# A change to a kernel

A Trainium2 kernel in raw Bass. Each change is traced through the code before it is run; then its result is given, and at the end why.

## The inputs

From the reference program:

~~~python
kernel_name = 'mk_gnn_resnorm_d1_gnn_r32_179265'
_drawn_inputs = setup_inputs
def setup_inputs(seed: int=0):
    np.random.seed(seed)
    _w = jnp.asarray
    def _rec_inputs():
        import jax
        import jax.numpy as jnp
        _gk = jax.random.key(seed)
        x = -0.0003713 + 1 * jax.random.normal(jax.random.fold_in(_gk, 1), (3125, 128), jnp.float32)
        src = jax.random.randint(jax.random.fold_in(_gk, 2), (50000,), 0, 3125, jnp.int32)
        dst = jax.random.randint(jax.random.fold_in(_gk, 3), (50000,), 0, 3125, jnp.int32)
        _o = jnp.argsort(dst, stable=True)
        src = src[_o]
        dst = dst[_o]
        return (x, src, dst)
    x, src, dst = _rec_inputs()
    def _L0_gnn_setup():
        import jax, jax.numpy as jnp
        import numpy as np
        N_NODES = 3125
        N_EDGES = 18750
        H = 128
        NUM_STEPS = 5
        key = jax.random.key(seed)
        ks = jax.random.split(key, 8)
        s = 0.05
        return {'x': jax.random.normal(ks[0], (N_NODES, H), dtype=jnp.float32), 'edge_index': jax.random.randint(ks[1], (2, N_EDGES), 0, N_NODES, dtype=jnp.int64), 'W_msg': jax.random.normal(ks[2], (H, H), dtype=jnp.float32) * s, 'b_msg': jax.random.normal(ks[3], (H,), dtype=jnp.float32) * s, 'W_ih': jax.random.normal(ks[4], (3 * H, H), dtype=jnp.float32) * s, 'W_hh': jax.random.normal(ks[5], (3 * H, H), dtype=jnp.float32) * s, 'b_ih': jax.random.normal(ks[6], (3 * H,), dtype=jnp.float32) * s, 'b_hh': jax.random.normal(ks[7], (3 * H,), dtype=jnp.float32) * s}
    _L0_gnn_all = _L0_gnn_setup()
    _L0_gnn_in = {k: v for k, v in _L0_gnn_all.items() if k in ('W_msg', 'b_msg', 'W_ih', 'W_hh', 'b_ih', 'b_hh')}
    del _L0_gnn_all
    return {'x': x, 'src': src, 'dst': dst, 'L0_gnn_W_msg': _L0_gnn_in['W_msg'], 'L0_gnn_b_msg': _L0_gnn_in['b_msg'], 'L0_gnn_W_ih': _L0_gnn_in['W_ih'], 'L0_gnn_W_hh': _L0_gnn_in['W_hh'], 'L0_gnn_b_ih': _L0_gnn_in['b_ih'], 'L0_gnn_b_hh': _L0_gnn_in['b_hh']}
def setup_inputs(seed=0):
    import zlib
    import numpy as np
    out = dict(_drawn_inputs(seed))
    spreads = {}
    factors = {}
    for name, (base, spread) in spreads.items():
        noise = np.random.default_rng([zlib.crc32(name.encode()), seed]).standard_normal(out[name].shape)
        drawn = base * np.exp(spread * noise) if base else spread * noise
        out[name] = jnp.asarray(drawn.astype(out[name].dtype))
    for name, factor in factors.items():
        out[name] = (out[name] * factor).astype(out[name].dtype)
    return out
~~~

## The kernel

This version passes the check below. Parts that the changes do not touch are left out, as marked.

~~~python
from contextlib import ExitStack
import concourse.bass as bass
from concourse import mybir
ALU = mybir.AluOpType
ACT = mybir.ActivationFunctionType
F32 = mybir.dt.float32
F32R = mybir.dt.float32r
BF16 = mybir.dt.bfloat16
I32 = mybir.dt.int32
U8 = mybir.dt.uint8
P = 128
H = 128
STEPS = 5
EPS = 1e-5
ROUND = 1.5 * 2.0 ** 23
GROUP = 16
RANGES = P // GROUP
PLANES = 3
WIN = 320
HALF = 64
REPEAT = 128
BANKS = 8
BANK = 512
COLS = 5
KEYS = 6
HIGH, LOW = 6, 22
DUP = 2
LEGS = 7
HOTS = 3
STAGED = 8
LATE = 4
SLOTS = 10
LINE = 32
LOG_256 = 5.545177444479562
R_BANK, Z_BANK, IN_BANK, HN_BANK = 0, 1, 2, 7
AGG_BANKS = (4, 5)
MSG_BANKS = (3, 6)
COUNT_BANKS = (6, 7)
LATE_BANK = 6
W_BANKS = (6, 5)
X_BANKS = (3, 2)
SLOT_BANKS = (0, 1, 7)
KEY_BANKS = (6, 0)
MSG_BANKS_FIRST = (4, 5)
ROWS_BANK, SUM_BANK = 0, 3
SOONER = 4
SPREAD_AT, USE_AT = 7, 9
STORED_TOO = (0, 3)
GATES_AT = 6
GATES_AT_END = 4
BY_ACT = (2, 5, 8, 11)
def gnn_kernel(nc, x, src, dst, w_msg, b_msg, w_ih, w_hh, b_ih, b_hh, out):
    N = x.shape[0]
    E = src.shape[0]
    KT = -(-N // P)
    GT = P // GROUP
    TAIL = N - (KT - 1) * P
    GLAST = -(-TAIL // GROUP)
    KLAST = GLAST * GROUP
    PT = GT // 2
    FULL_PAIRS = (KT - 1) * PT
    PAIRS = KT * PT
    NP = (KT - 1) * P + KLAST
    LW = NP // LEGS
    CW = -(-NP // (PLANES * RANGES * 4)) * 4
    WORDS = RANGES * CW
    WIDE = (LEGS - 1) * LW
    DR = 125
    DW = E // DR
    UNITS = -(-KT // 2)
    PIECES = UNITS
    FB = NP // BANKS
    SIDES = 2
    assert (KT - 1) % 2 == 0 and LW * LEGS == NP <= PLANES * WORDS and LW <= BANK and LW % 2 == 0
    assert CW == HIGH * LOW and LOW % DUP == 0
    assert DR * DW == E and 2 * KLAST == P and WIN > 2 * REPEAT and WIN == 2 * P + HALF and 2 * HALF == P
    assert PAIRS <= P and GLAST == PT and FB * BANKS == NP
    with ExitStack() as ctx:
        def sb(name, shape, dt):
            return ctx.enter_context(nc.sbuf_tensor(name, shape, dt))
        def sem(name):
            return ctx.enter_context(nc.semaphore(name))
        def lines(size):
            return -(-size // LINE) * LINE
        ARENA = lines(nc.sbuf_base)
        end = [0]
        def at(name, shape, dt, offset):
            size = 1 if dt == U8 else 2 if dt == BF16 else 4
            for n in shape[1:]:
                size *= n
            end[0] = max(end[0], offset + lines(size))
            return nc.alloc_sbuf_tensor_at(name, shape, dt, offset=ARENA + offset)
        class Row:
            def __init__(self, offset):
                self.offset = offset
            def next(self, name, shape, dt):
                size = 2 if dt == BF16 else 4
                for n in shape[1:]:
                    size *= n
                tensor = at(name, shape, dt, self.offset)
                self.offset += lines(size)
                return tensor
        kept = Row(0)
        A = kept.next("A", [P, KT, WORDS], I32)
        A_bytes = A[:, :, :].rearrange("p k w -> p (k w)").bitcast(U8).rearrange(
            "p (k w b) -> p k w b", k=KT, b=4)
        parts = kept.next("parts", [P, KT, 2, H], F32R)
        parts_f32 = parts[:, :, :, :].rearrange("p k t h -> p (k t h)").bitcast(F32).rearrange(
            "p (k t h) -> p k t h", k=KT, t=2)
        y = kept.next("y", [P, KT, H], F32)
        AT_WORK = kept.offset
        counting = Row(AT_WORK)
        spread = counting.next("spread", [P, 2, WIDE], F32R)
        stage = counting.next("stage", [P, STAGED, 2, CW], I32)
        AT_HOTS = counting.offset
        iota_high = counting.next("iota_high", [P, HIGH, DUP], BF16)[:, :, :]
        iota_low = counting.next("iota_low", [P, LOW], BF16)[:, :]
        iota_key = counting.next("iota_key", [P, P, KEYS], BF16)[:, :, :]
        hot_key = counting.next("hot_key", [P, HOTS, P, KEYS], BF16)
        hot_row = counting.next("hot_row", [P, HOTS, COLS, CW], BF16)
        hot_high = counting.next("hot_high", [P, 2, PT * COLS, HIGH, DUP], BF16)
        hot_low = counting.next("hot_low", [P, 2, PT * COLS, LOW], BF16)
        keyT = counting.next("keyT", [P, PAIRS, KEYS], BF16)
        highT = counting.next("highT", [P, PAIRS * COLS, DUP], BF16)
        lowT = counting.next("lowT", [P, PAIRS * COLS, DUP], BF16)
        valT = counting.next("valT", [P, PAIRS * COLS, DUP], BF16)
        late = at("late", [P, LATE, LW], F32R, AT_HOTS)
        assert LATE * LW * 4 <= counting.offset - AT_HOTS
        later = Row(AT_WORK)
        ring = later.next("ring", [P, SLOTS, 2, LW], F32R)
        def work(name):
            return later.next(name, [P, LW], F32)[:, :]
        gate_r, pre_n, cand = work("gate_r"), work("pre_n"), work("cand")
        diff = pre_n
        gate_z = [work("gate_z0"), work("gate_z1")]
        agg = [work("agg0"), work("agg1")]
        apart = Row(max(later.offset, counting.offset))
        AT_FIRST = apart.offset
        first = apart.next("first", [P, NP], F32)
        msg32_later = apart.next("msg32_later", [P, 2, 2, H], F32)
        msg32_first = at("msg32_first", [P, 2, 2, H], F32, AT_FIRST)
# ... lines 142 to 166 left out
        def gen(name, n, dt=F32):
            return general.next(name, [P, n], dt)[:, :]
# ... lines 169 to 175 left out
        hT = sb("hT", [P, NP], F32)
        ident = sb("ident", [P, P], F32)
        wT = sb("wT", [P, 7, P], F32)
# ... lines 179 to 181 left out
        PS = ctx.enter_context(nc.psum_tensor("PS", [P, BANKS, BANK], F32))
        bih = small[:, 0:3]
        bhh = small[:, 3:6]
# ... lines 185 to 192 left out
        before = small[0:PAIRS, 17:19]
# ... lines 194 to 203 left out
        flag = small[0:1, 33:34].bitcast(I32)
        def span(flat, b):
            return flat[:, b * LW:(b + 1) * LW]
        def segments(lo, hi):
            found = []
            while lo < hi:
                a, w = divmod(lo, WORDS)
                n = min(hi - lo, WORDS - w)
                found.append((a, w, w + n, lo))
                lo += n
            return found
        def width(u):
            return min(2, KT - 2 * u)
        def tiles_of(u):
            return slice(2 * u, 2 * u + width(u))
        dst_in, w_in, b_in, x_in = sem("dst_in"), sem("w_in"), sem("b_in"), [sem("x_in0"), sem("x_in1")]
        tail_zeroed, zeroed, consts_made, keys_zeroed, lines_made = (
            sem(n) for n in ("tail_zeroed", "zeroed", "consts_made", "keys_zeroed", "lines_made"))
        prep_chain = sem("prep_chain")
        below_made, rows_counted, rows_set, rows_in, starts_set = (
            sem(n) for n in ("below_made", "rows_counted", "rows_set", "rows_in", "starts_set"))
        src_in, win_dst_in = sem("src_in"), sem("win_dst_in")
        planes_made, planes_kept, keys_kept, factors_made = (
            sem(n) for n in ("planes_made", "planes_kept", "keys_kept", "factors_made"))
        slots_made, slots_turned, slots_kept = sem("slots_made"), sem("slots_turned"), sem("slots_kept")
        distance_made, matched_made, repeats_made, matched_summed, flag_set = (
            sem(n) for n in ("distance_made", "matched_made", "repeats_made", "matched_summed", "flag_set"))
        w_turned, w_kept, x_turned, x_kept = (sem(n) for n in ("w_turned", "w_kept", "x_turned", "x_kept"))
        hots_ready, counted, count_kept = sem("hots_ready"), sem("counted"), sem("count_kept")
        stored = [sem("stored0"), sem("stored1")]
        stored_too = [sem("stored_too0"), sem("stored_too1")]
        spread_made, spread_used, late_made, late_used = (
            sem(n) for n in ("spread_made", "spread_used", "late_made", "late_used"))
        first_made, kept_by_act, kept_by_dve = (sem(n) for n in ("first_made", "kept_by_act", "kept_by_dve"))
        h_ready, msg_made, msg32_ready, high_ready, parts_ready = (
            sem(n) for n in ("h_ready", "msg_made", "msg32_ready", "high_ready", "parts_ready"))
        made_by_pool, made_by_act, ring_used = sem("made_by_pool"), sem("made_by_act"), sem("ring_used")
        agg_made, agg_kept, rz_made, n_made, rz_ready, n_half, pre_ready, cand_ready, d_made, zd_made = (
            sem(n) for n in ("agg_made", "agg_kept", "rz_made", "n_made", "rz_ready", "n_half", "pre_ready",
                             "cand_ready", "d_made", "zd_made"))
        out_turned, y_made, stats_made, quad_made, std_made, rstd_made, res_made, out_stored, out_stored_too = (
            sem(n) for n in ("out_turned", "y_made", "stats_made", "quad_made", "std_made", "rstd_made", "res_made",
                             "out_stored", "out_stored_too"))
        gs_src_in, gs_idle, gs_consts, gs_rows, gs_msg_made, gs_msg_kept, gs_msg_stored = (
            sem(n) for n in ("gs_src_in", "gs_idle", "gs_consts", "gs_rows", "gs_msg_made", "gs_msg_kept", "gs_msg_stored"))
        gs_index, gs_edges_in, gs_hot, gs_used, gs_summed, gs_agg_kept = (
            sem(n) for n in ("gs_index", "gs_edges_in", "gs_hot", "gs_used", "gs_summed", "gs_agg_kept"))
        gs_gates_made, gs_rz_ready, gs_half, gs_pre_ready, gs_cand_ready, gs_d_made, gs_zd_made = (
            sem(n) for n in ("gs_gates_made", "gs_rz_ready", "gs_half", "gs_pre_ready", "gs_cand_ready", "gs_d_made",
                             "gs_zd_made"))
        messages = nc.dram_tensor("messages", (N, H), F32, kind="Internal").ap()
        MU = -(-KT // 4)
        dst_2d = dst.rearrange("(a b) -> a b", b=DW)
        src_2d = src.rearrange("(a b) -> a b", b=DW)
        def by_tile(nodes, tiles, a, z):
            return nodes[a * P:z * P, :].rearrange("(k p) h -> p k h", p=P), tiles[:, a:z, :]
        def last_tile(nodes, tiles):
            return nodes[(KT - 1) * P:N, :], tiles[0:TAIL, KT - 1, :]
        COLS_OF = ((0, 1, 2), (2, 3, 4))
        def sides(p):
            return range(2 if p < FULL_PAIRS else 1)
        PLANE_AT, LOW_AT, HIGH_AT, KEY_AT = range(4)
        def placing(p, side):
            k, q = divmod(p, PT)
            row = side * P // 2 + q * GROUP
            return (A[row:row + GROUP, k, :].rearrange("c (r w) -> c r w", r=RANGES),
                    stage[:, p % STAGED, side % len(sides(p)), :])
        def landed(k):
            return 16 * (GT - len(STORED_TOO)) * (k // 2 + 1)
        def landed_too(k):
            return 16 * len(STORED_TOO) * (k // 2 + 1)
        SPREADS = tuple(segments(0, WIDE))
        SPREAD_FOR = tuple(max(i for i, s in enumerate(SPREADS) if s[3] < (j + 1) * LW) + 1 for j in range(LEGS - 1))
        ITEMS = tuple((k, j) for k in range(KT) for j in range(LEGS - 1))
        def items_until(p):
            return max(0, p - USE_AT) * (LEGS - 1) // PT
        CASTS = tuple((k, i) for k in range(KT) for i in range(len(SPREADS)))
        def casts_until(p):
            k, n = divmod(max(0, p - SPREAD_AT), PT)
            return len(SPREADS) * k + min(n, len(SPREADS))
        EARLY = 8
        BEFORE_GATES = 3
        IN_FIRST = {2: (0,), 4: (1, 2), 6: (3, 4)}
        AT_PIECE = {7: (10,), 8: (11,), 9: (12,)}
        AT_PIECE_FIRST = {1: (5,), 2: (6,), 3: (7,), 6: (8, 9), 7: (10,), 8: (11,), 9: (12,)}
        def leg_of(p):
            return min(p, NP - 1) // LW
        def unit_needs(u):
            return leg_of(2 * P * (u + 1) - 1) + 1
        def late_units(t):
            return range(5 if t == 1 else EARLY + 2, UNITS)
        SEQUENCE = tuple((t, b, e) for t in range(1, STEPS) for b in range(LEGS) for e in range(PIECES))
        SLOT_OF = {at_piece: n for n, at_piece in enumerate(SEQUENCE)}
        MADE, USED = {}, {}
# ... lines 298 to 309 left out
        def slot_free(at_piece):
            n = SLOT_OF[at_piece]
            return USED[SEQUENCE[n - SLOTS]] if n >= SLOTS else None
        def expansions(at_piece):
            t, b, e = at_piece
            for a, w, z, lo in segments(b * LW, (b + 1) * LW):
                o = lo - b * LW
                yield (ring[:, SLOT_OF[at_piece] % SLOTS, 0:width(e), o:o + z - w],
                       A_bytes[:, tiles_of(e), w:z, a])
        ENDS = [0] + [min((b + 1) * LW // P, KT) for b in range(LEGS - 1)] + [KT]
        QUADS = tuple(range(ENDS[b], ENDS[b + 1]) for b in range(LEGS))
        RES_DONE = tuple(ENDS[1:])
        assert all(len(q) <= 4 for q in QUADS)
        def rows(k):
            return KLAST if k == KT - 1 else P
        def msg32(t, i):
            buffer = msg32_first if t == 0 else msg32_later
            return buffer[:, (t * UNITS + i) % 2, :, :]
        def msg_bank(t, i):
            return (MSG_BANKS_FIRST if t == 0 else MSG_BANKS)[(t * UNITS + i) % 2]
        block = ctx.enter_context(nc.Block())
        @block.sync
        def _(sp):
            with nc.allow_non_contiguous_dma(reason="the first edge of each row, 125 numbers"):
                sp.dma_start(first_dst, dst_2d[:, 0:1]).then_inc(dst_in, 16)
            for a, z in ((0, 6), (6, 12)):
                nodes, tiles = by_tile(x, y, a, z)
                sp.dma_start(tiles, nodes).then_inc(x_in[0], 16)
            sp.wait_ge(rows_in, 32)
            for a, z in ((12, 18), (18, KT - 1)):
                nodes, tiles = by_tile(x, y, a, z)
                sp.dma_start(tiles, nodes).then_inc(x_in[1], 16)
            sp.wait_ge(tail_zeroed, 1)
            nodes, tile = last_tile(x, y)
            sp.dma_start(tile, nodes).then_inc(x_in[1], 16)
            sp.wait_ge(flag_set, 1)
            fast = sp.value_load(flag, min_val=0, max_val=1)
            with sp.If(fast == 1):
                for p in range(PAIRS):
                    k, q = divmod(p, PT)
                    sp.wait_ge(count_kept, p + 1)
                    for side in range(1 if q in STORED_TOO else 2):
                        to, data = placing(p, side)
                        sp.dma_start(to, data).then_inc(stored[k % 2], 16)
            with sp.Else():
                sp.dma_start(g_dst[0:DR, :], dst_2d).then_inc(gs_src_in, 16)
                sp.dma_start(g_src[0:DR, :], src_2d).then_inc(gs_src_in, 16)
                with sp.Fori(0, STEPS) as t:
                    sp.wait_ge(gs_msg_kept, t * MU + (MU + 1))
                    nodes, tiles = by_tile(messages, g_msg, 0, KT - 1)
                    sp.dma_start(nodes, tiles).then_inc(gs_msg_stored, 16)
                    nodes, tile = last_tile(messages, g_msg)
                    sp.dma_start(nodes, tile).then_inc(gs_msg_stored, 16)
                sp.wait_ge(gs_msg_stored, 32 * STEPS + 16)
            for b in range(LEGS):
                tiles = QUADS[b]
                sp.wait_ge(res_made, RES_DONE[b])
                nodes, places = by_tile(out, y, tiles[0], min(tiles[-1] + 1, KT - 1))
                sp.dma_start(nodes, places).then_inc(out_stored, 16)
            sp.wait_ge(out_stored, 16 * LEGS)
        @block.gpsimd
        def _(pool):
            nc.gpsimd.iota(thr_row[0:DR, :, :].rearrange("p s (k q) -> p s k q", q=PT),
                           pattern=[[P // 2, SIDES], [P, KT], [GROUP, PT]], base=0, channel_multiplier=0,
                           allow_small_or_imprecise_dtypes=True)
            nc.gpsimd.iota(pair_no, pattern=[[0, 1]], base=0, channel_multiplier=1)
            nc.gpsimd.iota(pair_place, pattern=[[0, 1]], base=0, channel_multiplier=GROUP,
                           allow_small_or_imprecise_dtypes=True)
            nc.gpsimd.memset(ones, 1.0).then_inc(consts_made, 1)
            nc.gpsimd.memset(ident[:, :], 0.0).then_inc(zeroed, 1)
# ... lines 380 to 397 left out
            nc.gpsimd.iota(iota_key.rearrange("p m c -> p (m c)"), pattern=[[1, P], [0, KEYS]], base=1,
                           channel_multiplier=0, allow_small_or_imprecise_dtypes=True).then_inc(lines_made, 1)
            pool.wait_ge(starts_set, 1)
            for data, to, landed_in in ((src_2d, win_src, src_in), (dst_2d, win_dst, win_dst_in)):
# ... lines 402 to 425 left out
                def hold_wait(n):
                    pool.wait_ge(gs_idle, n)
                    nc.gpsimd.tensor_tensor(g_idle[:, 1:2], g_idle[:, 0:1], g_idle[:, 0:1], ALU.add).then_inc(gs_idle, 1)
# ... lines 429 to 440 left out
        def _(pe):
            def message(t, u):
                n_before = t * UNITS + u
                if t > 0:
                    pe.wait_ge(h_ready, (t - 1) * LEGS + unit_needs(u))
                else:
                    pe.wait_ge(x_kept, u // 2 + 1)
                if n_before >= 2:
                    pe.wait_ge(msg32_ready, n_before - 1)
                for k in range(2 * u, 2 * u + width(u)):
                    for side in range(2 if k == KT - 1 else 1):
                        n = rows(k)
                        mm = pe.matmul(PS[side * n:(side + 1) * n, msg_bank(t, u), k % 2 * H:(k % 2 + 1) * H],
                                       hT[:, k * P:k * P + n], wT[:, 6, :], start=True, stop=True)
                mm.then_inc(msg_made, 1)
            def turn_nodes(i):
                if i >= 2:
                    pe.wait_ge(x_kept, i - 1)
                for k in range(4 * i, min(4 * i + 4, KT)):
                    n = rows(k)
                    mm = pe.transpose(PS[:, X_BANKS[i % 2], (k % 4) * P:(k % 4) * P + n], y[0:n, k, :], ident[0:n, 0:n])
                mm.then_inc(x_turned, 1)
            def turn_back(g):
                if g >= 2:
                    pe.wait_ge(y_made, g - 1)
                for n, k in enumerate(QUADS[g]):
                    mm = pe.transpose(PS[0:rows(k), MSG_BANKS[g % 2], n * P:(n + 1) * P],
                                      hT[:, k * P:k * P + rows(k)], ident[:, :])
                mm.then_inc(out_turned, 1)
# ... lines 470 to 485 left out
            for i, slots in enumerate((plane, low, high, key)):
# ... lines 487 to 496 left out
                mm.then_inc(slots_turned, 1)
            pe.wait_ge(x_kept, 3)
            pe.wait_ge(matched_made, 1)
            pe.wait_ge(repeats_made, 1)
# ... lines 501 to 507 left out
            with pe.If(fast == 1):
                def count(p):
                    if p >= 2:
                        pe.wait_ge(count_kept, p - 1)
                    pe.wait_ge(hots_ready, p + 1)
                    for side in sides(p):
                        for n, c in enumerate(COLS_OF[side]):
                            mm = pe.matmul(PS[:, COUNT_BANKS[p % 2], side * CW:(side + 1) * CW],
                                           hot_key[:, p % HOTS, :, 3 * side + n], hot_row[:, p % HOTS, c, :],
                                           start=(n == 0), stop=(n == 2))
                    mm.then_inc(counted, 1)
                def both_parts(k, bank, moving):
                    last = 1 if k == KT - 1 else 2
                    for part in range(last):
                        mm = pe.matmul(PS[:, bank, 0:LW], parts[:, k, part, :], moving, start=(k == 0 and part == 0),
                                       stop=(k == KT - 1), skip_group_check=True)
                    return mm
                def wide(k, j):
                    if j == 0:
                        pe.wait_ge(parts_ready, k // 2 + 1)
                    if (k, MSG_BANKS_FIRST[0]) == (0, j):
                        pe.wait_ge(msg32_ready, UNITS)
                    pe.wait_ge(spread_made, k * len(SPREADS) + SPREAD_FOR[j])
                    return both_parts(k, j, spread[:, k % 2, j * LW:(j + 1) * LW])
                def last_leg(k):
                    pe.wait_ge(late_made, k + 1)
                    return both_parts(k, LATE_BANK, late[:, k % LATE, :])
                for p in range(PAIRS):
                    count(p)
                    if 3 + p < -(-KT // 4):
                        turn_nodes(3 + p)
                    if SOONER + p < UNITS:
                        message(0, SOONER + p)
                    for k, j in ITEMS[items_until(p):items_until(p + 1)]:
                        wide(k, j).then_inc(spread_used, 1)
                pe.wait_ge(count_kept, PAIRS)
                to_do = ITEMS[items_until(PAIRS):]
                whole = [(k, j) for k, j in to_do if k == KT - 2]
                for k, j in to_do:
                    if k < KT - 2:
                        wide(k, j).then_inc(spread_used, 1)
                for k in range(KT - 2):
                    last_leg(k).then_inc(late_used, 1)
                for k, j in whole:
                    wide(k, j).then_inc(spread_used, 1)
# ... lines 553 to 556 left out
                def gates(t, b, units=()):
                    done = t * LEGS + b
                    hb = span(hT[:, :], b)
                    gb = agg[b % 2]
                    if t == 0:
                        gb = span(first[:, :], b)
                        if b == 0:
                            pe.wait_ge(kept_by_act, 2)
                            pe.wait_ge(kept_by_dve, 1)
                        elif b == 1:
                            pe.wait_ge(kept_by_act, 4)
                            pe.wait_ge(kept_by_dve, 3)
                    else:
                        pe.wait_ge(agg_kept, done - LEGS + 1)
                    if done:
                        pe.wait_ge(rz_ready, done)
                    for g, bank in enumerate((R_BANK, Z_BANK)):
                        pe.matmul(PS[:, bank, 0:LW], wT[:, 3 + g, :], hb, start=True, stop=False)
                        mm = pe.matmul(PS[:, bank, 0:LW], wT[:, g, :], gb, start=False, stop=True)
                    mm.then_inc(rz_made, 1)
                    for u in units:
                        message(t + 1, u)
                    if done:
                        pe.wait_ge(pre_ready, done)
                    pe.matmul(PS[:, HN_BANK, 0:LW], wT[:, 5, :], hb, start=True, stop=True)
                    pe.matmul(PS[:, IN_BANK, 0:LW], wT[:, 2, :], gb, start=True, stop=True).then_inc(n_made, 1)
                for b in range(LEGS):
                    gates(0, b, IN_FIRST.get(b, ()))
                def product(t, b, e):
                    at_piece = (t, b, e)
                    pe.wait_ge(*MADE[at_piece])
                    for k in range(2 * e, 2 * e + width(e)):
                        last = 1 if k == KT - 1 else 2
                        for part in range(last):
                            mm = pe.matmul(PS[:, AGG_BANKS[(t * LEGS + b) % 2], 0:LW], parts[:, k, part, :],
                                           ring[:, SLOT_OF[at_piece] % SLOTS, k % 2, :],
                                           start=(k == 0 and part == 0), stop=(k == KT - 1))
                    mm.then_inc(USED[at_piece][0], 1)
                def step(t):
                    last = t == STEPS - 1
                    for b in range(LEGS):
                        banks_used = (t - 1) * LEGS + b
                        if banks_used >= 2:
                            pe.wait_ge(agg_kept, banks_used - 1)
                        for e in range(PIECES):
                            if b == 0:
                                for u in (AT_PIECE_FIRST if t == 1 else AT_PIECE).get(e, ()):
                                    message(t, u)
                                pe.wait_ge(parts_ready, t * UNITS + e + 1)
                            if b > 0 and e == (GATES_AT_END if b == LEGS - 1 and not last else GATES_AT):
                                gates(t, b - 1)
                                if last and b >= 2:
                                    pe.wait_ge(h_ready, t * LEGS + b - 1)
                                    turn_back(b - 2)
                            product(t, b, e)
                            if b == LEGS - 1 and not last and 1 <= e <= EARLY:
                                message(t + 1, e - 1)
                    if not last:
                        message(t + 1, EARLY)
                        message(t + 1, EARLY + 1)
                    gates(t, LEGS - 1)
# ... lines 618 to 622 left out
            with pe.Else():
                for i in range(3, -(-KT // 4)):
                    turn_nodes(i)
                pe.wait_ge(x_kept, -(-KT // 4))
                pe.wait_ge(gs_consts, 1)
                pe.wait_ge(h_ready, BANKS)
                with pe.Fori(0, STEPS) as t:
# ... lines 630 to 652 left out
                    for b in range(BANKS):
# ... lines 654 to 658 left out
                        pe.matmul(PS[:, 4, 0:FB], wT[:, 5, :], hb, start=True, stop=True)
                        pe.matmul(PS[:, 5, 0:FB], wT[:, 2, :], gb, start=True, stop=True).then_inc(gs_gates_made, 1)
                pe.wait_ge(h_ready, STEPS * BANKS + BANKS)
                for g in range(LEGS):
                    turn_back(g)
        @block.scalar
        def _(act):
# ... lines 666 to 670 left out
            with nc.allow_non_contiguous_dma(reason="biases to partitions, 384 numbers each"):
                act.dma_start(bih, b_ih.rearrange("(g p) -> p g", p=P)).then_inc(b_in, 16)
                act.dma_start(bhh, b_hh.rearrange("(g p) -> p g", p=P)).then_inc(b_in, 16)
            act.wait_ge(w_turned, 1)
            nc.scalar.activation(wT[:, 0:4, :], PS[:, W_BANKS[0], :].rearrange("p (g h) -> p g h", g=4), ACT.Copy)
            nc.scalar.activation(wT[:, 4:7, :], PS[:, W_BANKS[1], 0:3 * P].rearrange("p (g h) -> p g h", g=3),
                                 ACT.Copy).then_inc(w_kept, 1)
            def keep_nodes(i):
                lo, hi = 4 * i * P, min(4 * (i + 1) * P, NP)
                act.wait_ge(x_turned, i + 1)
                nc.scalar.activation(hT[:, lo:hi], PS[:, X_BANKS[i % 2], 0:hi - lo], ACT.Copy).then_inc(x_kept, 1)
            def high_part(t, u):
                act.wait_ge(msg32_ready, t * UNITS + u + 1)
                if width(u) == 2:
                    nc.scalar.activation(parts[:, 2 * u:2 * u + 2, 0, :], msg32(t, u), ACT.Copy).then_inc(high_ready, 1)
                else:
                    nc.scalar.activation(parts[0:KLAST, KT - 1, 0, :], msg32(t, u)[0:KLAST, 0, :], ACT.Copy)
                    nc.scalar.activation(parts[KLAST:P, KT - 1, 1, :], msg32(t, u)[KLAST:P, 0, :],
                                         ACT.Copy).then_inc(high_ready, 1)
            def deviation(groups):
                for g in groups:
                    a, z = QUADS[g][0], QUADS[g][-1] + 1
                    act.wait_ge(quad_made, g + 1)
                    if z == KT:
                        nc.scalar.activation(std[0:KLAST, z - 1, 0:1], mv[0:KLAST, z - 1, 1:2], ACT.Sqrt, bias=eps[0:KLAST, :])
                        z -= 1
                    nc.scalar.activation(std[:, a:z, 0], mv[:, a:z, 1], ACT.Sqrt, bias=eps).then_inc(std_made, 1)
# ... lines 698 to 701 left out
            act.wait_ge(planes_made, 1)
            nc.scalar.activation(plane[0:PAIRS, :, :], whole_plane[0:PAIRS, :, :], ACT.Copy).then_inc(planes_kept, 1)
            def turned(bank):
                return PS[:, bank, 0:COLS * PAIRS].rearrange("p (c n) -> p n c", c=COLS)
            def twice(i):
                return turned(SLOT_BANKS[i]).unsqueeze(3).to_broadcast([P, PAIRS, COLS, DUP])
            def by_pair(kept):
                return kept[:, :, :].rearrange("p (n c) d -> p n c d", c=COLS)
            act.wait_ge(slots_turned, PLANE_AT + 1)
            nc.scalar.activation(by_pair(valT), twice(PLANE_AT), ACT.Exp, scale=LOG_256).then_inc(slots_kept, 1)
            act.wait_ge(slots_turned, LOW_AT + 1)
            nc.scalar.activation(by_pair(lowT), twice(LOW_AT), ACT.Copy).then_inc(slots_kept, 1)
            act.wait_ge(slots_turned, HIGH_AT + 1)
            nc.scalar.activation(by_pair(highT), twice(HIGH_AT), ACT.Copy).then_inc(slots_kept, 1)
            act.wait_ge(consts_made, 3)
            act.wait_ge(slots_made, KEY_AT)
# ... lines 718 to 722 left out
            act.wait_ge(slots_turned, KEY_AT + 1)
            nc.scalar.activation(keyT[:, :, 0:2], turned(KEY_BANKS[0])[:, :, 0:2], ACT.Copy)
            nc.scalar.activation(keyT[0:HALF, :, 2], turned(KEY_BANKS[0])[0:HALF, :, 2], ACT.Copy).then_inc(slots_kept, 1)
            act.wait_ge(flag_set, 1)
            fast = act.value_load(flag, min_val=0, max_val=1)
            with act.If(fast == 1):
                def keep_count(p):
                    k, q = divmod(p, PT)
                    if k >= 2 and q == 0:
                        act.wait_ge(stored[k % 2], landed(k - 2))
                        act.wait_ge(stored_too[k % 2], landed_too(k - 2))
                    act.wait_ge(counted, p + 1)
                    n = len(sides(p))
                    nc.scalar.activation(stage[:, p % STAGED, 0:n, :],
                                         PS[:, COUNT_BANKS[p % 2], 0:n * CW].rearrange("p (s w) -> p s w", s=n),
                                         ACT.Copy).then_inc(count_kept, 1)
                def spread_bytes(k, i):
                    a, w, z, lo = SPREADS[i]
                    if i == 0:
                        act.wait_ge(stored[k % 2], landed(k))
                        act.wait_ge(stored_too[k % 2], landed_too(k))
                        if k >= 2:
                            act.wait_ge(spread_used, (LEGS - 1) * (k - 1))
                    nc.scalar.activation(spread[:, k % 2, lo:lo + z - w], A_bytes[:, k, w:z, a], ACT.Copy).then_inc(spread_made, 1)
                for p in range(PAIRS):
                    keep_count(p)
                    if 3 + p < -(-KT // 4):
                        keep_nodes(3 + p)
                    if 1 <= p < 1 + UNITS - SOONER:
                        high_part(0, SOONER + p - 1)
                    for k, i in CASTS[casts_until(p):casts_until(p + 1)]:
                        spread_bytes(k, i)
                for k, i in CASTS[casts_until(PAIRS):]:
                    spread_bytes(k, i)
                for bank in (0, 2, 3, 5):
                    act.wait_ge(first_made, bank + 1)
                    nc.scalar.activation(first[:, bank * LW:(bank + 1) * LW], PS[:, bank, 0:LW], ACT.Copy).then_inc(kept_by_act, 1)
                def keep_agg(t, b):
                    done = (t - 1) * LEGS + b
                    act.wait_ge(agg_made, done + 1)
                    if b >= 2 or t >= 2:
                        act.wait_ge(n_made, done + LEGS - 1)
                    nc.scalar.activation(agg[b % 2], PS[:, AGG_BANKS[(t * LEGS + b) % 2], 0:LW], ACT.Copy).then_inc(agg_kept, 1)
                def sigmoids(t, b):
                    done = t * LEGS + b
                    act.wait_ge(rz_made, done + 1)
                    if done:
                        act.wait_ge(n_half, done)
                    nc.scalar.activation(gate_r, PS[:, R_BANK, 0:LW], ACT.Sigmoid, bias=brz[:, 0:1])
                    if done >= 2:
                        act.wait_ge(zd_made, done - 1)
                    nc.scalar.activation(gate_z[done % 2], PS[:, Z_BANK, 0:LW], ACT.Sigmoid, bias=brz[:, 1:2]).then_inc(rz_ready, 1)
                def candidate(t, b):
                    done = t * LEGS + b
                    act.wait_ge(pre_ready, done + 1)
                    if done:
                        act.wait_ge(h_ready, done)
                    nc.scalar.activation(cand, pre_n, ACT.Tanh, bias=bih[:, 2:3]).then_inc(cand_ready, 1)
                def expand(t, b, e):
                    at_piece = (t, b, e)
                    if slot_free(at_piece):
                        act.wait_ge(*slot_free(at_piece))
                    for to, data in expansions(at_piece):
                        last = nc.scalar.activation(to, data, ACT.Copy)
                    last.then_inc(made_by_act, 1)
# ... lines 788 to 838 left out
            with act.Else():
# ... lines 840 to 842 left out
                with act.Fori(0, STEPS) as t:
# ... lines 844 to 846 left out
                    for b in range(BANKS):
# ... lines 848 to 850 left out
                        act.wait_ge(gs_pre_ready, t * BANKS + (b + 1))
                        nc.scalar.activation(cand[:, 0:FB], pre_n[:, 0:FB], ACT.Tanh, bias=bih[:, 2:3]).then_inc(gs_cand_ready, 1)
                deviation(range(LEGS))
            act.wait_ge(res_made, KT)
            nodes, tile = last_tile(out, y)
            act.dma_start(nodes, tile).then_inc(out_stored_too, 16)
            act.wait_ge(out_stored_too, 16)
        @block.vector
        def _(dve):
            order = [0]
            def link(ins):
                order[0] += 1
                ins.then_inc(prep_chain, 1)
                dve.wait_ge(prep_chain, order[0])
            def message(t, u):
                w = width(u)
                n_before = t * UNITS + u
                dve.wait_ge(msg_made, n_before + 1)
                if n_before >= 2:
                    dve.wait_ge(parts_ready, n_before - 1)
                nc.vector.tensor_tensor(msg32(t, u)[:, 0:w, :],
                                        PS[:, msg_bank(t, u), 0:w * H].rearrange("p (k h) -> p k h", k=w),
                                        bmsg[:, :].unsqueeze(1).to_broadcast([P, w, H]),
                                        ALU.add).then_inc(msg32_ready, 1)
            def low_part(t, u):
                dve.wait_ge(high_ready, t * UNITS + u + 1)
                if width(u) == 2:
                    nc.vector.tensor_tensor(parts[:, 2 * u:2 * u + 2, 1, :], msg32(t, u),
                                            parts_f32[:, 2 * u:2 * u + 2, 0, :], ALU.subtract).then_inc(parts_ready, 1)
                else:
                    nc.vector.tensor_tensor(parts[KLAST:P, KT - 1, 0, :], msg32(t, u)[KLAST:P, 0, :],
                                            parts_f32[KLAST:P, KT - 1, 1, :], ALU.subtract).then_inc(parts_ready, 1)
            def both(t, units):
                for u in units:
                    if u == units[0]:
                        message(t, u)
                    if u < units[-1]:
                        message(t, u + 1)
                    low_part(t, u)
# ... lines 890 to 944 left out
            dve.wait_ge(src_in, 32)
            nc.vector.tensor_scalar(planes, nodes, -(WORDS - 1) / 2, 1.0 / WORDS, ALU.add, ALU.mult).then_inc(planes_made, 1)
            dve.wait_ge(planes_made, 1)
            link(nc.vector.scalar_tensor_tensor(out=words, in0=planes, scalar=-float(WORDS), in1=nodes, op0=ALU.mult, op1=ALU.add))
# ... lines 949 to 965 left out
            def pairs_of(k):
                return slice(k * PT * COLS, (k + 1) * PT * COLS)
            def high_and_low(k):
                nc.vector.tensor_tensor(hot_high[:, k % 2, :, :, :],
                                        iota_high.unsqueeze(1).to_broadcast([P, PT * COLS, HIGH, DUP]),
                                        highT[:, pairs_of(k), :].unsqueeze(2).to_broadcast([P, PT * COLS, HIGH, DUP]),
                                        ALU.is_equal).then_inc(factors_made, 1)
                nc.vector.tensor_tensor(hot_low[:, k % 2, :, :].rearrange("p n (b d) -> p n b d", d=DUP),
                                        iota_low.rearrange("p (b d) -> p b d", d=DUP).unsqueeze(1).to_broadcast([P, PT * COLS, LOW // DUP, DUP]),
                                        lowT[:, pairs_of(k), :].unsqueeze(2).to_broadcast([P, PT * COLS, LOW // DUP, DUP]),
                                        ALU.is_equal).then_inc(factors_made, 1)
            def high_times_value(k):
                dve.wait_ge(factors_made, 3 * k + 1)
                nc.vector.tensor_tensor(hot_high[:, k % 2, :, :, :], hot_high[:, k % 2, :, :, :],
                                        valT[:, pairs_of(k), :].unsqueeze(2).to_broadcast([P, PT * COLS, HIGH, DUP]),
                                        ALU.mult).then_inc(factors_made, 1)
# ... lines 982 to 997 left out
            with dve.If(fast == 1):
                def one_hots(p):
# ... lines 1000 to 1009 left out
                    nc.vector.tensor_tensor(
                        hot_row[:, p % HOTS, 0:n, :].rearrange("p c (a b d) -> p c a b d", a=HIGH, d=DUP),
                        highs.unsqueeze(3).to_broadcast([P, n, HIGH, LOW // DUP, DUP]),
                        lows.unsqueeze(2).to_broadcast([P, n, HIGH, LOW // DUP, DUP]), ALU.mult).then_inc(hots_ready, 1)
                    if k + 1 < KT and q == HOTS - 1:
                        high_and_low(k + 1)
                    if k + 1 < KT and q == PT - 1:
                        high_times_value(k + 1)
                for p in range(PAIRS):
# ... lines 1019 to 1024 left out
                for k in range(KT):
                    dve.wait_ge(stored[k % 2], landed(k))
                    dve.wait_ge(stored_too[k % 2], landed_too(k))
                    if k >= LATE:
                        dve.wait_ge(late_used, k - LATE + 1)
                    a, w, z, lo = segments(WIDE, NP)[0]
                    nc.vector.tensor_copy(late[:, k % LATE, :], A_bytes[:, k, w:z, a]).then_inc(late_made, 1)
                for bank in (1, 4, LATE_BANK):
                    dve.wait_ge(first_made, bank + 1)
                    nc.vector.tensor_copy(first[:, bank * LW:(bank + 1) * LW], PS[:, bank, 0:LW]).then_inc(kept_by_dve, 1)
                def before_tanh(t, b):
                    done = t * LEGS + b
                    dve.wait_ge(n_made, done + 1)
                    dve.wait_ge(rz_ready, done + 1)
                    if done:
                        dve.wait_ge(h_ready, done)
                    nc.vector.scalar_tensor_tensor(out=pre_n, in0=PS[:, HN_BANK, 0:LW], scalar=bhh[:, 2:3], in1=gate_r,
                                                   op0=ALU.add, op1=ALU.mult).then_inc(n_half, 1)
                    dve.wait_ge(n_half, done + 1)
                    nc.vector.tensor_tensor(pre_n, PS[:, IN_BANK, 0:LW], pre_n, ALU.add).then_inc(pre_ready, 1)
                def less_cand(t, b):
                    dve.wait_ge(cand_ready, t * LEGS + b + 1)
                    nc.vector.tensor_tensor(diff, span(hT[:, :], b), cand, ALU.subtract).then_inc(d_made, 1)
                def times_z(t, b):
                    done = t * LEGS + b
                    dve.wait_ge(d_made, done + 1)
                    nc.vector.tensor_tensor(diff, gate_z[done % 2], diff, ALU.mult).then_inc(zd_made, 1)
                def new_h(t, b):
                    dve.wait_ge(zd_made, t * LEGS + b + 1)
                    nc.vector.tensor_tensor(span(hT[:, :], b), cand, diff, ALU.add).then_inc(h_ready, 1)
                def after_tanh(t, b):
                    less_cand(t, b)
                    times_z(t, b)
                    new_h(t, b)
                for b in range(LEGS):
                    before_tanh(0, b)
                    for u in IN_FIRST.get(b, ()):
                        message(1, u)
                    after_tanh(0, b)
                    for u in IN_FIRST.get(b, ()):
                        low_part(1, u)
                def step(t):
                    last = t == STEPS - 1
                    both(t, late_units(t))
                    for b in range(1, LEGS - 1):
                        before_tanh(t, b - 1)
                        after_tanh(t, b - 1)
                        if last and b >= 2:
                            statistics(b - 2)
                    b = LEGS - 1
                    if last:
                        before_tanh(t, b - 1)
                        after_tanh(t, b - 1)
                        statistics(b - 2)
                        norm(range(LEGS - 3))
                    else:
                        both(t + 1, range(BEFORE_GATES))
                        before_tanh(t, b - 1)
                        message(t + 1, 3)
                        less_cand(t, b - 1)
                        message(t + 1, 4)
                        low_part(t + 1, 3)
                        times_z(t, b - 1)
                        message(t + 1, 5)
                        low_part(t + 1, 4)
                        new_h(t, b - 1)
                        message(t + 1, 6)
                        low_part(t + 1, 5)
                        message(t + 1, 7)
                        low_part(t + 1, 6)
                        low_part(t + 1, 7)
                        both(t + 1, range(EARLY, EARLY + 2))
                    before_tanh(t, b)
                    after_tanh(t, b)
# ... lines 1099 to 1103 left out
            with dve.Else():
# ... lines 1105 to 1111 left out
                with dve.Fori(0, STEPS) as t:
# ... lines 1113 to 1127 left out
                    for b in range(BANKS):
# ... lines 1129 to 1133 left out
                        dve.wait_ge(gs_half, c + (b + 1))
                        nc.vector.tensor_tensor(pre_n[:, 0:FB], PS[:, 5, 0:FB], pre_n[:, 0:FB], ALU.add).then_inc(gs_pre_ready, 1)
                        dve.wait_ge(gs_cand_ready, c + (b + 1))
                        nc.vector.tensor_tensor(diff[:, 0:FB], hb, cand[:, 0:FB], ALU.subtract).then_inc(gs_d_made, 1)
                        dve.wait_ge(gs_d_made, c + (b + 1))
                        nc.vector.tensor_tensor(diff[:, 0:FB], gate_z[0][:, 0:FB], diff[:, 0:FB], ALU.mult).then_inc(gs_zd_made, 1)
                        dve.wait_ge(gs_zd_made, c + (b + 1))
                        nc.vector.tensor_tensor(hb, cand[:, 0:FB], diff[:, 0:FB], ALU.add).then_inc(h_ready, 1)
                for g in range(LEGS):
                    statistics(g)
                norm(range(LEGS))
_INS = ['x', 'src', 'dst', 'L0_gnn_W_msg', 'L0_gnn_b_msg', 'L0_gnn_W_ih', 'L0_gnn_W_hh', 'L0_gnn_b_ih', 'L0_gnn_b_hh']
def kernel(**inputs):
# ... lines 1147 to 1152 left out
    for name in _INS:
        a = _np.ascontiguousarray(inputs[name])
        arrays[f"in_{name}"] = a
        args.append(nc.dram_tensor(f"in_{name}", a.shape, _mybir.dt.from_np(a.dtype), kind="ExternalInput").ap())
    args.append(nc.dram_tensor("out", inputs['x'].shape, _mybir.dt.float32, kind="ExternalOutput").ap())
# ... lines 1158 to 1161 left out
~~~

## The check

Each version is built for the chip and then run in the instruction-level simulator with its race detector on. The run must end, and the outputs must be finite and agree with the reference within bounds. A version can fail by a data race, a semaphore race, a deadlock, NaN or inf, wrong values, a read of memory that it has not written, or a refusal by the build. The simulator fills memory that was never written with NaN and refuses most reads of bytes that still belong to an earlier tile. The race detector takes semaphore waits and drains, with what follows from them, as order. Queue order serves between TensorE's matmuls and transposes, except in the row-tile case below; on another engine it does not order a compute instruction's write after an earlier compute instruction's read, whatever the distance. It also counts as data races, when nothing orders them, two engines on one PSUM bank and 32-partition quadrant, reads included; two matmuls from different row tiles of one tiling mode into one bank and quadrant; and two Pool instructions in which different Q7 cores both read or both write the same 16 partitions, the cores being counted from each operand's start partition. A wait on an engine's compute instruction covers its earlier compute instructions. Most reads of SBUF or PSUM bytes last written under another tensor's name are refused, padding included.

## Change 1, to the kernel above

~~~diff
--- before.py
+++ after.py
@@ -42,8 +42,10 @@
 SLOT_BANKS = (0, 1, 7)
 KEY_BANKS = (6, 0)
 MSG_BANKS_FIRST = (4, 5)
+HN_BANKS_FIRST = (0, 1)
 ROWS_BANK, SUM_BANK = 0, 3
 SOONER = 4
+HN_AT = 2
 SPREAD_AT, USE_AT = 7, 9
 STORED_TOO = (0, 3)
 GATES_AT = 6
@@ -107,7 +109,10 @@
         parts = kept.next("parts", [P, KT, 2, H], F32R)
         parts_f32 = parts[:, :, :, :].rearrange("p k t h -> p (k t h)").bitcast(F32).rearrange(
             "p (k t h) -> p k t h", k=KT, t=2)
+        AT_Y = kept.offset
         y = kept.next("y", [P, KT, H], F32)
+        first_hn = at("first_hn", [P, NP], F32, AT_Y)
+        assert NP <= KT * H
         AT_WORK = kept.offset
         counting = Row(AT_WORK)
         spread = counting.next("spread", [P, 2, WIDE], F32R)
@@ -234,6 +239,7 @@
         stored_too = [sem("stored_too0"), sem("stored_too1")]
         spread_made, spread_used, late_made, late_used = (
             sem(n) for n in ("spread_made", "spread_used", "late_made", "late_used"))
+        hn_made, hn_kept, x_back = sem("hn_made"), sem("hn_kept"), sem("x_back")
         first_made, kept_by_act, kept_by_dve = (sem(n) for n in ("first_made", "kept_by_act", "kept_by_dve"))
         h_ready, msg_made, msg32_ready, high_ready, parts_ready = (
             sem(n) for n in ("h_ready", "msg_made", "msg32_ready", "high_ready", "parts_ready"))
@@ -351,6 +357,12 @@
                     for side in range(1 if q in STORED_TOO else 2):
                         to, data = placing(p, side)
                         sp.dma_start(to, data).then_inc(stored[k % 2], 16)
+                sp.wait_ge(n_half, LEGS)
+                for a, z in ((0, 6), (6, 12), (12, 18), (18, KT - 1)):
+                    nodes, tiles = by_tile(x, y, a, z)
+                    sp.dma_start(tiles, nodes).then_inc(x_back, 16)
+                nodes, tile = last_tile(x, y)
+                sp.dma_start(tile, nodes).then_inc(x_back, 16)
             with sp.Else():
                 sp.dma_start(g_dst[0:DR, :], dst_2d).then_inc(gs_src_in, 16)
                 sp.dma_start(g_src[0:DR, :], src_2d).then_inc(gs_src_in, 16)
@@ -532,8 +544,18 @@
                 def last_leg(k):
                     pe.wait_ge(late_made, k + 1)
                     return both_parts(k, LATE_BANK, late[:, k % LATE, :])
+                def candidates_with_h(b):
+                    pe.wait_ge(x_kept, -(-((b + 1) * LW) // (4 * P)))
+                    if b >= 2:
+                        pe.wait_ge(hn_kept, b - 1)
+                    pe.matmul(PS[:, HN_BANKS_FIRST[b % 2], 0:LW], wT[:, 5, :], span(hT[:, :], b), start=True,
+                              stop=True).then_inc(hn_made, 1)
                 for p in range(PAIRS):
                     count(p)
+                    if HN_AT <= p < HN_AT + LEGS:
+                        candidates_with_h(p - HN_AT)
+                    if p == USE_AT:
+                        pe.wait_ge(hn_kept, LEGS)
                     if 3 + p < -(-KT // 4):
                         turn_nodes(3 + p)
                     if SOONER + p < UNITS:
@@ -578,7 +600,8 @@
                         message(t + 1, u)
                     if done:
                         pe.wait_ge(pre_ready, done)
-                    pe.matmul(PS[:, HN_BANK, 0:LW], wT[:, 5, :], hb, start=True, stop=True)
+                    if t:
+                        pe.matmul(PS[:, HN_BANK, 0:LW], wT[:, 5, :], hb, start=True, stop=True)
                     pe.matmul(PS[:, IN_BANK, 0:LW], wT[:, 2, :], gb, start=True, stop=True).then_inc(n_made, 1)
                 for b in range(LEGS):
                     gates(0, b, IN_FIRST.get(b, ()))
@@ -736,6 +759,10 @@
                     nc.scalar.activation(stage[:, p % STAGED, 0:n, :],
                                          PS[:, COUNT_BANKS[p % 2], 0:n * CW].rearrange("p (s w) -> p s w", s=n),
                                          ACT.Copy).then_inc(count_kept, 1)
+                def keep_candidates(b):
+                    act.wait_ge(x_turned, -(-KT // 4) if b >= 3 else 4)
+                    act.wait_ge(hn_made, b + 1)
+                    nc.scalar.activation(span(first_hn, b), PS[:, HN_BANKS_FIRST[b % 2], 0:LW], ACT.Copy).then_inc(hn_kept, 1)
                 def spread_bytes(k, i):
                     a, w, z, lo = SPREADS[i]
                     if i == 0:
@@ -750,6 +777,8 @@
                         keep_nodes(3 + p)
                     if 1 <= p < 1 + UNITS - SOONER:
                         high_part(0, SOONER + p - 1)
+                    if HN_AT <= p < HN_AT + LEGS:
+                        keep_candidates(p - HN_AT)
                     for k, i in CASTS[casts_until(p):casts_until(p + 1)]:
                         spread_bytes(k, i)
                 for k, i in CASTS[casts_until(PAIRS):]:
@@ -1038,7 +1067,10 @@
                     dve.wait_ge(rz_ready, done + 1)
                     if done:
                         dve.wait_ge(h_ready, done)
-                    nc.vector.scalar_tensor_tensor(out=pre_n, in0=PS[:, HN_BANK, 0:LW], scalar=bhh[:, 2:3], in1=gate_r,
+                    if t == 0 and b == 0:
+                        dve.wait_ge(hn_kept, LEGS)
+                    nc.vector.scalar_tensor_tensor(out=pre_n, in0=PS[:, HN_BANK, 0:LW] if t else span(first_hn, b),
+                                                   scalar=bhh[:, 2:3], in1=gate_r,
                                                    op0=ALU.add, op1=ALU.mult).then_inc(n_half, 1)
                     dve.wait_ge(n_half, done + 1)
                     nc.vector.tensor_tensor(pre_n, PS[:, IN_BANK, 0:LW], pre_n, ALU.add).then_inc(pre_ready, 1)
@@ -1065,6 +1097,8 @@
                         low_part(1, u)
                 def step(t):
                     last = t == STEPS - 1
+                    if last:
+                        dve.wait_ge(x_back, 16 * 5)
                     both(t, late_units(t))
                     for b in range(1, LEGS - 1):
                         before_tanh(t, b - 1)
~~~

### Trace

1. The diff, hunk by hunk:
 - Constants `HN_BANKS_FIRST = (0, 1)` and `HN_AT = 2`.
 - `first_hn`, [P, NP] F32, is laid at `AT_Y`, the offset of `y`.
 - Semaphores `hn_made`, `hn_kept`, `x_back`.
 - Sync queue: after the count stores, wait `n_half` 7, then five DMAs of `x` into `y`, counted by `x_back`.
 - TensorE: `candidates_with_h(b)` at p = 2..8 into banks 0/1; wait `hn_kept` 7 at p = 9.
 - `gates`: the `HN_BANK` matmul only when t > 0.
 - ScalarE: `keep_candidates` copies banks 0/1 to `first_hn`.
 - VectorE: `before_tanh` reads `first_hn` at t = 0 after `hn_kept` 7; the last `step` waits `x_back` 80.

2. Sizes. N = 3125 gives KT = 25, TAIL = 3125 - 24*128 = 53, GLAST = 4, KLAST = 64, NP = 3136, LW = 448. `first_hn` occupies columns 0..3135 of each partition and `y` occupies 25*128 = 3200 columns, so the assert holds and SBUF does not grow. Tile 24 of `y` is columns 3072..3199; `first_hn` covers its columns 3072..3135 on all 128 partitions.

3. Are the transposes finished with `y` before `first_hn` lands? For b = 0, columns 0..447 lie on tiles 0..3; b = 1 reaches tile 6; b = 2 ends at column 1343, tile 10. `act.wait_ge(x_turned, ... 4)` covers tiles 0..15. For b = 3, columns 1344..1791 reach tile 13, and b = 6 reaches tile 24; the wait there is for all 7 groups. `x_turned` also follows the DMA loads of those tiles. The overwriting of live x is closed by these waits.

4. Can banks 0 and 1 still be in use at p = 2? ScalarE read them for `valT`, `lowT` and `keyT` before entering its branch. TensorE passes `count_kept` 1 in `count(2)`, an increment by a later ScalarE instruction, and this covers those reads. The counts themselves use banks 6 and 7, x uses 3 and 2, and messages use 4 and 5. Reuse at b = 2 waits `hn_kept` 1, at b = 6 `hn_kept` 5. The first `wide` comes at p = 9, where `items_until(10)` = 6//4 = 1, after `pe.wait_ge(hn_kept, LEGS)`. No bank collision remains between these matmuls, the copies out and the wide products.

5. Operands of the new matmul: `wT[:, 5, :]` and an fp32 span of `hT`, one 448-column output in one bank of 512. Its `x_kept` waits are ceil(448(b+1)/512): 1 for b = 0, 4 for b = 3, 7 for b = 6. hT columns up to 3135 need seven groups, so the last value is right. The `start=True` group is a single matmul, and no other group is open in banks 0 and 1 at p = 2..8 (step 4), so no accumulation state is shared with another open group.

6. Deadlock? `turn_nodes(3..6)` are issued at p = 0..3, `keep_nodes` likewise, so `x_turned` 7 is available before `keep_candidates(3)` at p = 5. At p = 8 ScalarE runs `high_part(0, 11)`, which needs `msg32_ready` 12, fed by message 11 from TensorE at p = 7. `spread_bytes(0, 0)` at p = 7 needs stores of tile 0 only, whose counts are p = 0..3. TensorE stands at p = 9 for `hn_kept` 7, supplied by ScalarE at p = 8; ScalarE's `keep_count(8)` needs count 8, already issued. No cycle.

7. The moved read at t = 0: `before_tanh(0, 0)` waits `hn_kept` 7, after which all seven spans have been written under the name `first_hn`. Both SBUF inputs, `first_hn` and `gate_r`, start at partition 0, so the quadrant hazard for two SBUF inputs on VectorE does not arise. `new_h(0, b)` rewrites `hT` after the same wait, which follows `hn_made`, so the early matmuls have read it. Bank 7 is simply left unused through t = 0; `n_made` stays on the IN matmul.

8. Does the reload race with `first_hn` reads? `sp.wait_ge(n_half, LEGS)` needs the seventh VectorE half-step, `before_tanh(0, 6)`, the last reader of `first_hn`. Each increment comes from VectorE, so 7 means every t = 0 leg. The five reload DMAs reach 16*5 = 80, and the last step waits for the full 80 before `statistics`. The Trainium skill's DMA page says only the complete count means that all data landed; 80 over five DMAs is complete. Ordered.

9. Does the reload restore every byte of `y` that is later read? The first four DMAs restore tiles 0..23 whole, by (0,6), (6,12), (12,18), (18,24). `last_tile` is `nodes[(KT - 1) * P:N, :], tiles[0:TAIL, KT - 1, :]`, hence partitions 0..52 of tile 24. Partitions 53..63 were originally supplied by the zeroing behind `tail_zeroed`, needed because `turn_nodes(6)` transposes `y[0:n, k, :]` with n = `rows(24)` = 64. No printed added line zeroes them again.

10. What do partitions 53..63 of tile 24 hold after the reload? `keep_candidates(6)` wrote columns 2688..3135 on all partitions, including columns 3072..3135, that is h = 0..63 of tile 24. Those bytes on partitions 53..63 remain last written as `first_hn`.

11. Are they read as `y`? `turn_back(6)` returns `rows(24)` = 64 rows to PSUM, and `deviation` reads `mv[0:KLAST, z - 1, 1:2]`, 64 partitions, with the same for `std`. The statistics for tile 24 are therefore formed on 64 partitions. The result is a residual normalisation with x held in `y`: `y_made` follows the turned h, and x reaches the sum through `y`. The body of `statistics` is left out, so the exact slice of its addition is unseen. The 64-row extents printed on both sides point to an addition reading `y[0:64, 24, :]`. Even an addition on 53 rows would leave 64-row moments reading partitions 53..63. Only an addition that overwrites these rows without reading `y` would avoid it.

12. Effect: those 11 rows are not stored, because `last_tile(out, y)` stops at 53, and their stale contents are finite. Output values would stand; the check, however, refuses most reads of bytes last written under another tensor's name, padding included.

13. Weighing: banks, waits, counts and queue order close. The one fault found is the tail padding of `y`, overwritten by `first_hn` and not rewritten before the last-step statistics. It occurs on every schedule, subject to the unseen slice. The forecast is a refused read of another tensor's bytes in the last leg's statistics.

Verdict before the run: it reads memory that it has not written, or goes out of bounds (chance of passing: 14 in 100).

### Result

The version read memory that it had not written, or went out of bounds.

~~~text
RuntimeError: Attempt to read data for sbuf tensor y_51 (id: 8) accessed memory that's potentially conflicting with
  - first_hn_52 (line 94, 
~~~

## Trying a fix

Steps 9 to 11 found it: `y_51` is likely read over the 11 padding rows, partitions 53..63 of tile 24, last written as `first_hn_52`. The message is cut after "line 94,". A repair can rewrite those rows as `y`; a sixth counted DMA needs no ordering against the reload.

~~~diff
--- before.py
+++ after.py
@@ -359,4 +359,5 @@
                         sp.dma_start(to, data).then_inc(stored[k % 2], 16)
                 sp.wait_ge(n_half, LEGS)
+                sp.dma_start(y[TAIL:KLAST, KT - 1, :], x[0:KLAST - TAIL, :]).then_inc(x_back, 16)
                 for a, z in ((0, 6), (6, 12), (12, 18), (18, KT - 1)):
                     nodes, tiles = by_tile(x, y, a, z)
@@ -1099,5 +1100,5 @@
                     last = t == STEPS - 1
                     if last:
-                        dve.wait_ge(x_back, 16 * 5)
+                        dve.wait_ge(x_back, 16 * 6)
                     both(t, late_units(t))
                     for b in range(1, LEGS - 1):
~~~

The new DMA fills `y[53:64, 24, :]` with 11 finite rows of `x`, disjoint from the other reloads and issued after the last read of `first_hn`. The wait rises to 96 for six DMAs. The padding rows are never stored, so their value is free if the statistics stay per row. The risk is a left-out read of `y` beyond 64 partitions of tile 24, or a race that the refused read hid; both look unlikely. Chance of passing: 85 in 100.

The patched version passed the check.

The pass confirms that rewriting partitions 53..63 of tile 24 as `y` ends the refusal, and that finite rows of `x` serve there; it does not name the reader, in left-out `statistics` as the cause guessed, and the patched version was not run on a chip. The patch removes the refused read for one extra small DMA and keeps the whole change. By the printed code it changes no stored output value: the padding rows held finite numbers before it and are never stored, so it meets the rule of the check and does not repair a wrong result. The printed code shows no second place to mend.

## Why change 1 failed

The deciding rule is the check's: most reads of bytes last written under another tensor's name are refused, padding included. Before the change no other tensor lay over `y` in the printed lines, so its tail padding, likely set by the left-out zeroing behind `tail_zeroed`, kept its name until the statistics. Only the checker objects: the printed code shows a chip storing none of these rows (not run).

The trace in hindsight. The forecast was right, and steps 9 and 10 decided it. Step 7 is too broad in "Bank 7 is simply left unused through t = 0": `COUNT_BANKS = (6, 7)`, so the counts, during which t = 0 messages run, use it, as step 4 itself says; the t = 0 gates leave it idle. Step 4 goes beyond the printed lines on `keyT`: the printed ScalarE reads for it take `turned(KEY_BANKS[0])`, bank 6, while `valT` and `lowT` are read from banks 0 and 1. Any read of `KEY_BANKS[1]`, bank 0, and the engine that makes it, are in left-out lines, so that part of the step is neither shown nor refuted. Step 11 rested on the left-out `statistics`, as it said, and step 9's zeroing behind `tail_zeroed` is also left out. The runs settle that some read of `y` met `first_hn` bytes. The patched version passed with rows of `x` in the padding, which supports step 12: output values do not depend on what those rows hold, as long as it is finite. The exact reader stays unnamed.

To carry over. When a scratch tensor is laid over a kept one that is later reloaded, compare the reload's partitions and columns with every later read, padding rows of the last tile included.
